# A change to a kernel

A Trainium2 kernel in Tile. Each change is traced through the code before it is run; then its result is given, and at the end why.

## The inputs

From the reference program:

~~~python
kernel_name = 'mk_seq_preln_d1_jaxref_r8_9670b2'
~~~

The reference program's inputs, by name, type and shape:

~~~text
L0_attn_x: float32 [16, 256, 128]
L0_attn_Wq: float32 [128, 128]
L0_attn_Wk: float32 [128, 128]
L0_attn_Wv: float32 [128, 128]
L0_attn_Wo: float32 [128, 128]
L0_ffn_Wqkv: float32 [6, 128, 3072]
L0_ffn_q_scale: float32 [6, 64]
L0_ffn_k_scale: float32 [6, 64]
L0_ffn_Wo: float32 [6, 1024, 128]
L0_ffn_ln_g: float32 [6, 128]
L0_ffn_ln_b: float32 [6, 128]
L0_ffn_W1: float32 [6, 128, 682]
L0_ffn_b1: float32 [6, 682]
L0_ffn_W2: float32 [6, 341, 128]
L0_ffn_b2: float32 [6, 128]
~~~

## The kernel

This version passes the check below.

~~~python
from contextlib import ExitStack
import concourse.bass as bass
import concourse.tile as tile
from concourse import mybir
from concourse._compat import with_exitstack
F32 = mybir.dt.float32
BF16 = mybir.dt.bfloat16
I32 = mybir.dt.int32
AF = mybir.ActivationFunctionType
ALU = mybir.AluOpType
AX = mybir.AxisListType
PSUM = bass.MemoryType.PSUM
NSEQ, S, E = 16, 256, 128
DEPTH = 6
HEADS = 16
DH = 64
INNER = HEADS * DH
NCH = INNER // 128
NG = HEADS // 4
WIN = 32
DI = 341
DI_PARTS = [(0, 128), (128, 128), (256, 85)]
NEG = -1.0e30
NEG2 = -(2.0**80)
C_ID, C_CEN, C_BLK, C_MEAN, C_POW = 0, 128, 256, 320, 321
C_CAUS, C_ONE, C_MASK = 325, 1349, 1350
C_ALL = 2374
V_G, V_B, V_B2, V_B1, V_QK = 0, 1, 2, 3, 9
V_ALL = 13
@with_exitstack
def tile_transformer(
    ctx: ExitStack,
    tc: tile.TileContext,
    x: bass.AP,
    wq: bass.AP,
    wk: bass.AP,
    wv: bass.AP,
    wo: bass.AP,
    f_wqkv: bass.AP,
    f_wo: bass.AP,
    f_w1: bass.AP,
    f_w2: bass.AP,
    f_vecs: bass.AP,
    consts: bass.AP,
    tables: bass.AP,
    out: bass.AP,
):
    nc = tc.nc
    P = 128
    const = ctx.enter_context(tc.tile_pool(name="const", bufs=1))
    cst = const.tile([P, C_CAUS], F32, name="cst")
    nc.sync.dma_start(cst, consts[:, 0:C_CAUS])
    ident = cst[:, C_ID : C_ID + 128]
    center = cst[:, C_CEN : C_CEN + 128]
    blk = [cst[:, C_BLK + 32 * k : C_BLK + 32 * k + 32] for k in range(2)]
    mean1 = cst[:, C_MEAN : C_MEAN + 1]
    mhalf = cst[:, C_POW : C_POW + 4]
    vecs = const.tile([P, DEPTH, V_ALL], F32, name="vecs")
    ident_b = const.tile([P, P], BF16, name="ident_b")
    nc.vector.tensor_copy(ident_b, ident)
    mask_b = const.tile([P, 2, 512], BF16, name="mask_b")
    qks = const.tile([P, DEPTH, 2, 2], F32, name="qks")
    yT = [const.tile([P, 2 * S], F32, name=f"yT_{b}") for b in range(NSEQ // 2)]
    def rsqrt(dst, src):
        n = dst.shape[-1]
        nc.gpsimd.tensor_tensor(dst, src, mhalf[:, :n], ALU.pow)
    last = {}
    engines = {e.engine for e in (nc.tensor, nc.vector, nc.scalar, nc.gpsimd)}
    def in_order(traced, pinned):
        for i in nc.cur_bb.bb.instructions[traced:]:
            if i.engine not in engines:
                continue
            if pinned and i.engine in last:
                tc.add_manual_dep(
                    i,
                    last[i.engine],
                    mybir.DependencyInfo(mybir.DependencyClass.NoSync, mybir.DependencyReason.DATA),
                    reason="in_order",
                )
            last[i.engine] = i.name
    with ExitStack() as st:
        wpool = st.enter_context(tc.tile_pool(name="w1", bufs=1))
        p4 = st.enter_context(tc.tile_pool(name="s1p4", bufs=4))
        p2 = st.enter_context(tc.tile_pool(name="s1p2", bufs=2))
        epool = st.enter_context(tc.tile_pool(name="w1e", bufs=1))
        e2 = st.enter_context(tc.tile_pool(name="s1e2", bufs=2))
        e3 = st.enter_context(tc.tile_pool(name="s1e3", bufs=3))
        ps_a = st.enter_context(tc.tile_pool(name="ps_a", bufs=6, space=PSUM))
        ps_b = st.enter_context(tc.tile_pool(name="ps_b", bufs=2, space=PSUM))
        def psum_b(name):
            return ps_b.tile([P, 512], F32, tag="b", name=name)
        x1 = [wpool.tile([P, 2, E], F32, name=f"x1_{s}") for s in range(NSEQ)]
        nc.sync.dma_start(x1[0], x[0].rearrange("(t p) e -> p t e", p=P))
        cst1 = epool.tile([P, C_ALL - C_CAUS], F32, name="cst1")
        nc.sync.dma_start(cst1, consts[:, C_CAUS:])
        one8 = cst1[:, C_ONE - C_CAUS : C_ONE - C_CAUS + 1]
        causal_b = epool.tile([P, 2, 4, P], BF16, name="causal_b")
        nc.vector.tensor_copy(causal_b, cst1[:, 0:1024].rearrange("p (a r n) -> p a r n", a=2, r=4))
        wq_sb = epool.tile([P, 512], F32, name="wq_sb")
        wk_sb = epool.tile([P, 512], F32, name="wk_sb")
        wv_sb = wpool.tile([P, E], F32, name="wv_sb")
        wo_sb = wpool.tile([P, E], F32, name="wo_sb")
        nc.scalar.dma_start(wq_sb, wq)
        nc.scalar.dma_start(wk_sb, wk)
        nc.scalar.dma_start(wv_sb, wv)
        nc.scalar.dma_start(wo_sb, wo)
        for s in range(1, NSEQ):
            nc.sync.dma_start(x1[s], x[s].rearrange("(t p) e -> p t e", p=P))
        nc.scalar.dma_start(vecs, f_vecs)
        for k in range(2):
            for half in range(2):
                for quarter in range(4):
                    r = 32 * quarter
                    col = V_QK + 2 * k + (half + quarter) % 2
                    nc.gpsimd.tensor_copy(qks[r : r + 32, :, k, half], vecs[r : r + 32, :, col])
        nc.gpsimd.tensor_copy(
            mask_b.rearrange("p a n -> p (a n)"), cst1[:, C_MASK - C_CAUS : C_MASK - C_CAUS + 1024]
        )
        vaug = [wpool.tile([P, 2, 16, 32], F32, name=f"vaug_{i}") for i in range(3)]
        for va in vaug:
            nc.gpsimd.memset(va, 0.0)
            nc.gpsimd.memset(va[:, :, :, 8:9], 1.0)
        tops = [epool.tile([P, 2, 4, 4, 32], F32, name=f"tops_{i}") for i in range(2)]
        for m in tops:
            nc.gpsimd.memset(m, 0.0)
        xns1, xnT1, q4s, k4s, q5s, exs1, o1s, ons, oTs, part = ({} for _ in range(10))
        def normed(s, tag):
            src = x1[s]
            stats = p4.tile([P, 2, 6], F32, tag="stats", name=f"st_{tag}{s}")
            mv = p4.tile([P, 2, 2], F32, tag="mv", name=f"mv_{tag}{s}")
            for t in range(2):
                nc.vector.bn_stats(stats[:, t, :], src[:, t, :])
                nc.vector.bn_aggr(mv[:, t, :], stats[:, t, :])
            var = p4.tile([P, 2], F32, tag="var", name=f"var_{tag}{s}")
            nc.vector.tensor_scalar(var, mv[:, :, 1], 1e-5, None, ALU.add)
            rstd = p4.tile([P, 2], F32, tag="rstd", name=f"rstd_{tag}{s}")
            rsqrt(rstd, var)
            xn = p2.tile([P, 2, E], F32, tag=f"xn{tag}", name=f"xn_{tag}{s}")
            for t in range(2):
                nc.gpsimd.tensor_scalar(
                    xn[:, t, :], src[:, t, :], mv[:, t, 0:1], rstd[:, t : t + 1], ALU.subtract, ALU.mult
                )
            xns1[s, tag] = xn
        def turned(s, tag):
            xn = xns1.pop((s, tag))
            if tag == "a":
                dst = xnT1[s] = p2.tile([P, S], F32, tag="xnT", name=f"xnT_{s}")
            else:
                dst = yT[s // 2][:, (s % 2) * S : (s % 2 + 1) * S]
            ps = psum_b(f"lnT_{tag}{s}")
            for t in range(2):
                nc.tensor.transpose(ps[:, t * P : (t + 1) * P], xn[:, t, :], ident)
            if tag == "a":
                nc.vector.tensor_copy(dst, ps[:, :S])
            else:
                nc.scalar.copy(dst, ps[:, :S])
        def project_qk(s, of_q):
            if of_q:
                dst = q4s[s] = e2.tile([P, 4, S], F32, tag="q4", name=f"q4_{s}")
            else:
                dst = k4s[s] = e3.tile([P, 4, S], F32, tag="k4", name=f"k4_{s}")
            w = wq_sb if of_q else wk_sb
            for gg in range(2):
                ps = psum_b(f"qk1_{s}").rearrange("p (g n) -> p g n", g=2)
                for g in range(2):
                    c = (2 * gg + g) * P
                    nc.tensor.matmul(ps[:, g, :], w[:, c : c + P], xnT1[s], start=True, stop=True)
                d = dst[:, 2 * gg : 2 * gg + 2]
                if of_q:
                    nc.scalar.copy(d, ps)
                else:
                    nc.vector.tensor_scalar(d, ps, one8, None, ALU.add)
        def project_v1(s):
            xnT = xnT1.pop(s)
            ps = psum_b(f"v1_{s}")
            for t in range(2):
                nc.tensor.matmul(ps[:, t * P : (t + 1) * P], xnT[:, t * P : (t + 1) * P], wv_sb, start=True, stop=True)
            nc.scalar.copy(
                vaug[s % 3][:, :, :, 0:8], ps[:, :S].rearrange("p (t h d) -> p t h d", t=2, d=8)
            )
        BLOCKS = ((0, 0), (1, 0), (1, 1))
        def round_of(name, down, across, a, b, masked):
            ps = [ps_a.tile([P, 512], F32, tag="a", name=f"{name}_{i}") for i in range(4)]
            if masked is not None:
                for r in range(4):
                    for i in range(4):
                        row = slice(32 * i, 32 * i + 32)
                        nc.tensor.matmul(
                            ps[i][32 * r : 32 * r + 32, :],
                            ident_b[row, row],
                            causal_b[row, masked, r].unsqueeze(1).to_broadcast([32, 4, P]),
                            start=True, stop=False, skip_group_check=True,
                        )
            for g in range(4):
                for i in range(4):
                    r = slice(32 * i, 32 * i + 32)
                    nc.tensor.matmul(
                        ps[i][:, g * P : (g + 1) * P],
                        a[r, g, down * P : (down + 1) * P],
                        b[r, g, across * P : (across + 1) * P],
                        start=masked is None,
                        stop=True,
                        skip_group_check=True,
                    )
            return ps
        def largest(s, rd):
            top = tops[s % 2]
            bq, bk = BLOCKS[rd]
            ps = round_of(f"sc1_{s}_{rd}", bq, bk, q4s[s], k4s[s], 0 if bq == bk else None)
            if rd:
                part[rd] = p2.tile([P, 4, 4], F32, tag=f"part{rd}", name=f"part_{s}_{rd}")
            for i in range(4):
                dst = part[rd][:, i, :] if rd else top[:, 0, :, i, 8]
                nc.vector.tensor_reduce(dst, ps[i].rearrange("p (g n) -> p g n", g=4), AX.X, ALU.max)
            if rd == 2:
                nc.vector.tensor_tensor(
                    top[:, 1, :, :, 8].rearrange("p g i -> p i g"), part[1], part[2], ALU.max
                )
        def lower(s):
            q4 = q4s.pop(s)
            q5 = q5s[s] = e2.tile([P, 4, S], F32, tag="q5", name=f"q5_{s}")
            for gg in range(2):
                ps = psum_b(f"mT_{s}_{gg}").rearrange("p (g n) -> p g n", g=2)
                for g in range(2):
                    for t in range(2):
                        nc.tensor.transpose(
                            ps[:, g, t * P : (t + 1) * P],
                            tops[s % 2][:, t, 2 * gg + g].rearrange("p i d -> p (i d)"),
                            ident,
                        )
                h = slice(2 * gg, 2 * gg + 2)
                nc.vector.tensor_tensor(q5[:, h], q4[:, h], ps, ALU.subtract)
        def weights(s, rd):
            bq, bk = BLOCKS[rd]
            ps = round_of(f"st1_{s}_{rd}", bk, bq, k4s[s], q5s[s], 1 if bq == bk else None)
            ex = exs1[s, rd] = p2.tile([P, 4, 4, P], F32, tag=f"ex1{rd}", name=f"ex1_{s}_{rd}")
            for i in range(4):
                nc.scalar.activation(
                    ex[:, i].rearrange("p g n -> p (g n)"), ps[i], AF.Exp, scale=float(8.0**-0.5)
                )
        def values(s, gg):
            va = vaug[s % 3]
            if gg == 0:
                o1s[s] = p2.tile([P, 4, S], F32, tag="o1", name=f"o1_{s}")
            ps = psum_b(f"po1_{s}_{gg}").rearrange("p (g n) -> p g n", g=2)
            for g in range(2):
                for rd, (bq, bk) in enumerate(BLOCKS):
                    for i in range(4):
                        nc.tensor.matmul(
                            ps[32 * i : 32 * i + 32, g, bq * P : (bq + 1) * P],
                            va[:, bk, 8 * gg + 4 * g + i, :],
                            exs1[s, rd][:, i, 2 * gg + g, :],
                            start=(bk == 0),
                            stop=(bk == bq),
                            skip_group_check=True,
                        )
            nc.scalar.copy(o1s[s][:, 2 * gg : 2 * gg + 2, :], ps)
        def divide(s):
            o_ = o1s.pop(s)
            on_ = ons[s] = p2.tile([P, 2, 16, 8], F32, tag="on", name=f"on_{s}")
            for t in range(2):
                ps = psum_b(f"ot1_{s}_{t}")
                for g in range(4):
                    nc.tensor.transpose(ps[:, g * P : (g + 1) * P], o_[:, g, t * P : (t + 1) * P], ident)
                ps = ps.rearrange("p (h d) -> p h d", d=32)
                rec = p4.tile([P, 16], F32, tag="rec1", name=f"rec1_{s}_{t}")
                nc.vector.reciprocal(rec, ps[:, :, 8])
                nc.vector.tensor_tensor(
                    on_[:, t], ps[:, :, 0:8], rec.unsqueeze(2).to_broadcast([P, 16, 8]), ALU.mult
                )
        def join(s):
            on_ = ons.pop(s)
            oT = oTs[s] = p2.tile([P, S], F32, tag="oT1", name=f"oT1_{s}")
            ps = psum_b(f"oT1_{s}")
            for t in range(2):
                nc.tensor.transpose(
                    ps[:, t * P : (t + 1) * P], on_[:, t].rearrange("p h d -> p (h d)"), ident
                )
            nc.scalar.copy(oT, ps[:, :S])
        def finish(s):
            oT = oTs.pop(s)
            ps = psum_b(f"pr1_{s}")
            for t in range(2):
                c = slice(t * P, (t + 1) * P)
                nc.tensor.matmul(ps[:, c], oT[:, c], wo_sb, start=True, stop=True)
            nc.vector.tensor_tensor(
                x1[s], ps[:, :S].rearrange("p (t e) -> p t e", t=2), x1[s], ALU.add
            )
            nc.sync.dma_start(out[s].rearrange("(t p) e -> p t e", p=P), x1[s])
        def on(s, f, *a):
            if 0 <= s < NSEQ:
                f(s, *a)
        for s in range(-3, NSEQ + 3):
            traced = len(nc.cur_bb.bb.instructions)
            on(s, largest, 0)
            on(s - 2, values, 0)
            on(s - 2, values, 1)
            on(s - 1, weights, 0)
            on(s - 2, divide)
            on(s + 2, turned, "a")
            on(s - 3, normed, "b")
            on(s, largest, 1)
            on(s + 1, project_qk, True)
            on(s - 1, weights, 1)
            on(s + 1, project_qk, False)
            on(s + 3, normed, "a")
            on(s, largest, 2)
            on(s + 1, project_v1)
            on(s - 2, join)
            on(s - 3, turned, "b")
            on(s - 1, weights, 2)
            on(s, lower)
            on(s - 2, finish)
            in_order(traced, True)
    with ExitStack() as st:
        p4 = st.enter_context(tc.tile_pool(name="p4", bufs=4))
        wpool = st.enter_context(tc.tile_pool(name="w2", bufs=1))
        p1 = st.enter_context(tc.tile_pool(name="p1", bufs=1))
        p2 = st.enter_context(tc.tile_pool(name="p2", bufs=2))
        p3 = st.enter_context(tc.tile_pool(name="p3", bufs=3))
        e2 = st.enter_context(tc.tile_pool(name="e2", bufs=2))
        e6 = st.enter_context(tc.tile_pool(name="e6", bufs=6))
        f5 = st.enter_context(tc.tile_pool(name="f5", bufs=5))
        f4 = st.enter_context(tc.tile_pool(name="f4", bufs=4))
        f2 = st.enter_context(tc.tile_pool(name="f2", bufs=2))
        fpool = st.enter_context(tc.tile_pool(name="f1", bufs=1))
        ps_o = st.enter_context(tc.tile_pool(name="ps_o", bufs=4, space=PSUM))
        ps_s = st.enter_context(tc.tile_pool(name="ps_s", bufs=2, space=PSUM))
        def psum2(name):
            return ps_s.tile([P, 2, 512], F32, tag="s", name=name)
        def psum1(name):
            return ps_o.tile([P, 512], F32, tag="o", name=name)
        vn = [wpool.tile([P, 2, NG, 2, DH], F32, name=f"vn_{u}") for u in range(2)]
        vs = [wpool.tile([P, 2, NG, 2, DH], F32, name=f"vs_{u}") for u in range(2)]
        def block(r, h):
            return 4 * (r // 2) + 2 * h + r % 2
        W = {}
        def load_qk(l, g):
            w = fpool.tile([P, 2, 2, P], F32, tag=f"wqk{g}", name=f"wqk_{l}_{g}")
            src = f_wqkv[l][:, : 2 * INNER].rearrange("p (k h t d) -> p k t h d", k=2, t=2, d=32)
            for k in range(2):
                for t in range(2):
                    nc.sync.dma_start(
                        w[:, k, t, :].rearrange("p (i d) -> p i d", d=32), src[:, k, t, 4 * g : 4 * g + 4, :]
                    )
            W["qk", g] = w
        def load_tables(l):
            ab = f2.tile([P, 2, 2, 2, S], F32, tag="ab", name=f"ab_{l}")
            nc.sync.dma_start(ab.rearrange("p k f t n -> p (k f t) n"), tables)
            for k in range(2):
                nc.gpsimd.tensor_tensor(
                    ab[:, k],
                    ab[:, k],
                    qks[:, l, k, :].unsqueeze(1).unsqueeze(3).to_broadcast([P, 2, 2, S]),
                    ALU.mult,
                )
            W["ab", l] = ab
        def load_v(l):
            W["v"] = wpool.tile([P, 2, NG, 2, DH], F32, tag="wv", name=f"wv_{l}")
            src = f_wqkv[l][:, 2 * INNER :].rearrange("p (g u y) -> p u g y", g=NG, u=2)
            for u in range(2):
                nc.sync.dma_start(W["v"][:, u].rearrange("p g x d -> p g (x d)"), src[:, u])
        def load_out(l):
            w = wpool.tile([P, 2, 4, E], F32, tag="wout", name=f"wout_{l}")
            for x in range(2):
                for g in range(2):
                    nc.sync.dma_start(
                        w[64 * x : 64 * x + 64, g],
                        f_wo[l].rearrange("(g x i d) e -> g x d i e", g=2, x=2, i=4, d=DH)[g, x],
                    )
            W["out"] = w
        def load_glu(l):
            w1 = wpool.tile([P, 2 * DI], F32, tag="w1", name=f"w1_{l}")
            nc.sync.dma_start(w1, f_w1[l])
            w2 = wpool.tile([P, 3, E], F32, tag="w2", name=f"w2_{l}")
            for i, (a, n) in enumerate(DI_PARTS):
                nc.sync.dma_start(w2[:n, i, :], f_w2[l][a : a + n, :])
            W["1"], W["2"] = w1, w2
        xs, sq2s, t12s, sq, tq, us, rn, kbs, ao, sims, exs, aTs, pos, xns, hs = ({} for _ in range(15))
        def shifted(dst, s):
            y = yT[s // 2][:, (s % 2) * S : (s % 2 + 1) * S]
            nc.gpsimd.tensor_copy(dst[0:64, :], y[0:64, :])
            nc.gpsimd.memset(dst[64:128, 0:1], 0.0)
            nc.gpsimd.tensor_copy(dst[64:128, 1:S], y[64:128, 0 : S - 1])
        def shift(n):
            xs[n] = f4.tile([P, S], F32, tag="xs", name=f"xs_{n}")
            shifted(xs[n], n % NSEQ)
        def proj_qk(n, g, k):
            l, s = divmod(n, NSEQ)
            if s == 0 and k == 0:
                load_qk(l, g)
                if g == 0:
                    load_tables(l)
            if k == 0:
                sq2s[n, g] = e2.tile([P, 2, 2, S], F32, tag="sq2", name=f"sq2_{n}_{g}")
                t12s[n, g] = e2.tile([P, 2, 2, 2, S], F32, tag="t12", name=f"t12_{n}_{g}")
            sq2, t12 = sq2s[n, g], t12s[n, g]
            ps = psum1(f"qk_{n}_{g}_{k}")
            for t in range(2):
                nc.tensor.matmul(ps[:, t * S : t * S + S], W["qk", g][:, k, t, :], xs[n], start=True, stop=True)
            nc.scalar.activation(sq2[:, k].rearrange("p t n -> p (t n)"), ps, AF.Square)
            nc.vector.tensor_tensor(
                t12[:, k].rearrange("p f t n -> p f (t n)"),
                ps.unsqueeze(1).to_broadcast([P, 2, 2 * S]),
                W["ab", l][:, k].rearrange("p f t n -> p f (t n)"),
                ALU.mult,
            )
            if k == 1:
                sq[n, g] = f5.tile([P, 2, S], F32, tag="sq", name=f"sq_{n}_{g}")
                tq[n, g] = e6.tile([P, 2, 2, S], F32, tag="tq", name=f"tq_{n}_{g}")
                nc.gpsimd.tensor_tensor(sq[n, g], sq2[:, :, 0, :], sq2[:, :, 1, :], ALU.add)
                for t in range(2):
                    nc.gpsimd.tensor_tensor(tq[n, g][:, t], t12[:, :, 0, t, :], t12[:, :, 1, 1 - t, :], ALU.add)
        def norms(n):
            ps = psum1(f"n_{n}")
            for k in range(2):
                for g in range(NG):
                    nc.tensor.matmul(
                        ps[32 * g : 32 * g + 32, :S], blk[k], sq[n, g][:, k], start=(k == 0), stop=(k == 1)
                    )
            n2 = p2.tile([P, 2, 2, 64], F32, tag="n2", name=f"n2_{n}")
            nc.scalar.copy(n2, ps[:, :S].rearrange("p (a h m) -> p h a m", a=2, h=2))
            return n2
        def roots(n, n2):
            ps = psum1(f"nT_{n}").rearrange("p (h g m) -> p h g m", h=4, g=4)
            for h in range(2):
                nc.tensor.transpose(
                    ps[:, h].rearrange("p g m -> p (g m)"), n2[:, h].rearrange("p a m -> p (a m)"), ident
                )
            x = p2.tile([P, 2, NG, 8], F32, tag="nx", name=f"nx_{n}")
            nc.vector.tensor_scalar(x, ps[:, 0:2, :, 0:8], 1e-24, None, ALU.max)
            y = p3.tile([P, 2, NG, 8], F32, tag="rn", name=f"rn_{n}")
            x_, y_ = (v.rearrange("p h g m -> p (h g m)") for v in (x, y))
            nc.vector.tensor_scalar(y_.bitcast(I32), x_.bitcast(I32), -0.5, 1597463007.0, ALU.mult, ALU.add)
            for _ in range(3):
                z = p4.tile([P, 64], F32, tag="nz", name=f"nz_{n}")
                nc.vector.tensor_tensor(z, x_, y_, ALU.mult)
                nc.vector.scalar_tensor_tensor(z, z, -0.5, y_, ALU.mult, ALU.mult)
                nc.vector.scalar_tensor_tensor(y_, z, 1.5, y_, ALU.add, ALU.mult)
            rn[n] = y
            kb = p1.tile([P, 2, NG, P], F32, tag="kb", name=f"kb_{n}")
            nc.gpsimd.tensor_copy(
                kb.rearrange("p h g (i d) -> p (h g) i d", d=32),
                y.rearrange("p h g m -> p (h g) m")[:, :, 4:8].unsqueeze(3).to_broadcast([P, 8, 4, 32]),
            )
            kbs[n] = kb
        def spread_k(n, j):
            ps = bcs[n, j] = psum1(f"bc_{n}_{j}").rearrange("p (g n) -> p g n", g=2)
            for g in range(2):
                for h in range(2):
                    nc.tensor.transpose(
                        ps[:, g].rearrange("p (a h m) -> p h a m", a=2, h=2)[:, h], kbs[n][:, h, 2 * j + g, :], ident
                    )
        def norm_k(n, j):
            if j == 0:
                for u in range(2):
                    us[n, u] = p3.tile([P, NG, 2, S], F32, tag="us", name=f"us_{n}_{u}")
            ps = bcs.pop((n, j))
            for a in range(2):
                g = 2 * j + a
                t4 = tq.pop((n, g))
                k = t4[:, :, 1]
                nc.vector.tensor_tensor(k, k, ps[:, a].unsqueeze(1).to_broadcast([P, 2, S]), ALU.mult)
                for u in range(2):
                    nc.sync.dma_start(us[n, u][:, g], t4[64 * u : 64 * u + 64])
        def proj_v(n, u, c):
            l, s = divmod(n, NSEQ)
            if u == 0 and c == 0 and s == 0:
                load_v(l)
            ps = psum1(f"v_{n}_{u}_{c}")
            nc.tensor.matmul(
                ps, xs[n][:, P * c : P * c + P], W["v"][:, u].rearrange("p g x d -> p (g x d)"), start=True, stop=True
            )
            v, w = vn[u], vs[u]
            if n == 0 and c == 0:
                nc.gpsimd.memset(w[0:WIN, 0], 0.0)
            nc.scalar.copy(v[:, c].rearrange("p g x d -> p (g x d)"), ps)
            nc.sync.dma_start(w[WIN:P, c], v[0 : P - WIN, c])
            if c == 0:
                nc.sync.dma_start(w[0:WIN, 1], v[P - WIN : P, 0])
        def masks(n, u):
            ps = sims[n, u] = psum2(f"sim_{n}_{u}")
            for r in range(4):
                for x in range(2):
                    w = 2 * x + r % 2
                    row = slice(32 * w, 32 * w + 32)
                    nc.tensor.matmul(
                        ps[WIN * r : WIN * r + WIN, x, :],
                        ident_b[row, row],
                        mask_b[row, 0 if r == 0 else 1, :],
                        start=True,
                        stop=False,
                        skip_group_check=True,
                    )
        def sim(n, u, g):
            ps, qk = sims[n, u], us[n, u]
            for h in range(2):
                for r in range(4):
                    c = block(r, h)
                    first = WIN if c == 0 else 0
                    col = 128 * g + 64 * h
                    for x in range(2):
                        part = slice(64 * x, 64 * x + 64)
                        nc.tensor.matmul(
                            ps[WIN * r : WIN * r + WIN, x, col + first : col + 64],
                            qk[part, g, 0, WIN * c : WIN * c + WIN],
                            qk[part, g, 1, WIN * (c - 1) + first : WIN * (c + 1)],
                            start=False,
                            stop=True,
                            skip_group_check=True,
                        )
        def soften(n, i):
            ps = sims[n, i // 2][:, i % 2]
            sm = p3.tile([P, NG, 2, 64], F32, tag="sm", name=f"sm_{n}_{i}")
            nc.vector.tensor_tensor(
                sm,
                ps.rearrange("p (g h k) -> p g h k", g=NG, h=2),
                rn[n].rearrange("p h g m -> p g h m")[:, :, :, i].unsqueeze(3).to_broadcast([P, NG, 2, 64]),
                ALU.mult,
            )
            seg = sm.rearrange("p g h k -> p (g h) k")
            mx = p4.tile([P, 8], F32, tag="mx", name=f"mx_{n}_{i}")
            nc.vector.tensor_reduce(mx, seg, AX.X, ALU.max)
            nc.gpsimd.tensor_tensor(seg, seg, mx.unsqueeze(2).to_broadcast([P, 8, 64]), ALU.subtract)
            sms[n, i] = sm
        def power(n, i):
            sm = sms.pop((n, i))
            ex = p4.tile([P, NG, P], F32, tag="ex", name=f"ex_{n}_{i}")
            nc.scalar.activation(ex.rearrange("p g k -> p (g k)"), sm.rearrange("p g h k -> p (g h k)"), AF.Exp)
            exs[n, i] = ex
        def share(n, i):
            seg = exs[n, i].rearrange("p g (h k) -> p (g h) k", h=2)
            rec = p4.tile([P, 8], F32, tag="rec", name=f"rec_{n}_{i}")
            nc.vector.tensor_reduce(rec, seg, AX.X, ALU.add)
            nc.vector.reciprocal(rec, rec)
            on = nc.vector if i == 1 else nc.gpsimd
            on.tensor_tensor(seg, seg, rec.unsqueeze(2).to_broadcast([P, 8, 64]), ALU.mult)
        def attn_T(n, i):
            ex = exs.pop((n, i))
            ps = psum1(f"aT_{n}_{i}").rearrange("p (g n) -> p g n", g=NG)
            for g in range(NG):
                nc.tensor.transpose(ps[:, g, :], ex[:, g], ident)
            aT = p3.tile([P, NG, P], F32, tag="aT", name=f"aT_{n}_{i}")
            nc.scalar.copy(aT, ps)
            aTs[n, i] = aT
        def attn_v(n, i):
            aT = aTs.pop((n, i))
            u, x = divmod(i, 2)
            if x == 0:
                pos[n, u] = psum2(f"po_{n}_{u}").rearrange("p h (x g m) -> p h x g m", x=2, g=2)
                ao[n, u] = p1.tile([P, 2, 2, 2, P], F32, tag=f"ao{u}", name=f"ao_{n}_{u}")
            po = pos[n, u]
            for g in range(2):
                for r in range(4):
                    v = (vs, vn)[r % 2][u]
                    for y in range(2):
                        for h in range(2):
                            nc.tensor.matmul(
                                po[DH * y : DH * y + DH, h, x, g, WIN * r : WIN * r + WIN],
                                v[64 * h : 64 * h + 64, r // 2, 2 * g + y, x, :],
                                aT[64 * h : 64 * h + 64, 2 * g + y, WIN * r : WIN * r + WIN],
                                start=True,
                                stop=True,
                                skip_group_check=True,
                            )
            nc.scalar.copy(ao[n, u][:, x], po[:, :, x])
        def project_out(n, u):
            l, s = divmod(n, NSEQ)
            if s == 0 and u == 0:
                load_out(l)
            a = ao.pop((n, u))
            ps = psum1(f"wo_{n}_{u}")
            for j in range(4):
                g, x = divmod(j, 2)
                nc.tensor.matmul(
                    ps[:, :S].rearrange("p (h m) -> p h m", h=2), W["out"][:, g, 2 * u + x, :], a[:, x, :, g, :],
                    start=(j == 0), stop=(j == 3)
                )
            y = yT[s // 2][:, (s % 2) * S : (s % 2 + 1) * S].rearrange("p (a h m) -> p h a m", a=2, h=2)
            nc.vector.tensor_tensor(y, ps[:, :S].rearrange("p (h a m) -> p h a m", h=2, a=2), y, ALU.add)
        x2s, bcs, sms = {}, {}, {}
        def glu_shift(m):
            b = m % 8
            x2 = x2s[m] = p1.tile([P, 2 * S], F32, tag="gl", name=f"x2_{m}")
            for i in range(2):
                shifted(x2[:, i * S : (i + 1) * S], 2 * b + i)
        def glu_center(m):
            x2 = x2s.pop(m)
            ps = psum1(f"cen_{m}")
            nc.tensor.matmul(ps, center, x2, start=True, stop=True)
            sq2 = p1.tile([P, 2 * S], F32, tag="h1", name=f"fsq_{m}")
            nc.scalar.activation(sq2, ps, AF.Square)
            xc = p1.tile([P, 2 * S], F32, tag="h2", name=f"xc_{m}")
            nc.scalar.copy(xc, ps)
            xns[m] = sq2, xc
        def glu_var(m):
            sq2, xc = xns[m]
            pv = psum1(f"pv_{m}")
            for t in range(4):
                nc.tensor.matmul(pv[:, t : t + 1], sq2[:, t * P : (t + 1) * P], mean1, start=True, stop=True)
            var = p4.tile([P, 4], F32, tag="var", name=f"var_{m}")
            nc.vector.tensor_scalar(var, pv[:, :4], 1e-5, None, ALU.add)
            rstd = p4.tile([P, 4], F32, tag="rstd", name=f"rstd_{m}")
            rsqrt(rstd, var)
            xns[m] = rstd, xc
        def glu_norm(m):
            l = m // 8
            rstd, xc = xns[m]
            ps = psum1(f"rs_{m}")
            for t in range(4):
                nc.tensor.matmul(
                    ps[:, t * P : (t + 1) * P],
                    rstd[:, t : t + 1].to_broadcast([P, P]),
                    ident,
                    start=True,
                    stop=True,
                    is_transpose=True,
                )
            xn = p1.tile([P, 2 * S], F32, tag="xn", name=f"xn_{m}")
            nc.vector.tensor_tensor(xn, ps, xc, ALU.mult)
            nc.gpsimd.tensor_scalar(xn, xn, vecs[:, l, V_G : V_G + 1], vecs[:, l, V_B : V_B + 1], ALU.mult, ALU.add)
            xns[m] = xn
        def glu_part(mm, i):
            l = mm // 8
            if mm % 8 == 0 and i == 0:
                load_glu(l)
            xn = xns[mm]
            a, m = DI_PARTS[i]
            pg, ph = psum1(f"hg_{mm}_{i}"), psum1(f"ha_{mm}_{i}")
            nc.tensor.matmul(pg[:m], W["1"][:, DI + a : DI + a + m], xn, start=True, stop=True)
            nc.tensor.matmul(ph[:m], W["1"][:, a : a + m], xn, start=True, stop=True)
            g = p1.tile([P, 2 * S], F32, tag="gl", name=f"g_{mm}_{i}")
            nc.scalar.activation(g[:m], pg[:m], AF.Gelu, bias=vecs[:m, l, V_B1 + 3 + i : V_B1 + 4 + i])
            h = p1.tile([P, 2 * S], F32, tag=f"h{i}", name=f"h_{mm}_{i}")
            nc.vector.scalar_tensor_tensor(
                h[:m], ph[:m], vecs[:m, l, V_B1 + i : V_B1 + i + 1], g[:m], ALU.add, ALU.mult
            )
            hs[mm, i] = h
        def glu_out(mm):
            l, b = divmod(mm, 8)
            ps = psum1(f"w2_{mm}")
            for i, (a, m) in enumerate(DI_PARTS):
                nc.tensor.matmul(ps, W["2"][:m, i, :], hs[mm, i][:m], start=(i == 0), stop=(i == 2))
            nc.vector.scalar_tensor_tensor(yT[b], ps, vecs[:, l, V_B2 : V_B2 + 1], yT[b], ALU.add, ALU.add)
        def leave(s):
            ps = psum1(f"fin_{s}")
            for t in range(2):
                c0 = (s % 2) * S + t * P
                nc.tensor.transpose(ps[:, t * P : (t + 1) * P], yT[s // 2][:, c0 : c0 + P], ident)
            res = p2.tile([P, 2, E], F32, tag="res", name=f"res_{s}")
            nc.sync.dma_start(res, out[s].rearrange("(t p) e -> p t e", p=P))
            nc.vector.tensor_tensor(res, ps[:, :S].rearrange("p (t e) -> p t e", t=2), res, ALU.add)
            nc.sync.dma_start(out[s].rearrange("(t p) e -> p t e", p=P), res)
        N = DEPTH * NSEQ
        def has(n):
            return 0 <= n < N
        def do(n, f, *a):
            if has(n):
                f(n, *a)
        n2s = {}
        def sums(n):
            n2s[n] = norms(n)
        def half(n, u):
            even = n % 2 == 0
            m = n // 2 - 1 if even else (n - 3) // 2
            glu = lambda m: 0 <= m < N // 2
            i, j = 2 * u, 2 * u + 1
            b, bu = (n, 0) if u else (n - 1, 1)
            bi, bj = 2 * bu, 2 * bu + 1
            do(b, share, bi)
            do(b, share, bj)
            do(n, sim, u, 0)
            do(n, sim, u, 1)
            for k in range(2):
                do(n + 2, proj_qk, i, k)
            if u == 0:
                do(n + 1, sums)
            else:
                do(n + 1, spread_k, 1)
                do(n + 1, norm_k, 1)
                if not even and glu(m):
                    glu_norm(m)
            do(n, sim, u, 2)
            do(n, sim, u, 3)
            do(n, soften, i)
            do(n, soften, j)
            do(n - 1, project_out, u)
            if u:
                do(n + 3, shift)
                if even and glu(m):
                    glu_shift(m)
            elif has(n + 1):
                roots(n + 1, n2s.pop(n + 1))
            do(b, attn_T, bi)
            do(b, attn_T, bj)
            do(n, proj_v, u, 0)
            do(b, attn_v, bi)
            if not even and u == 0 and glu(m):
                glu_center(m)
            do(n + 2, proj_qk, j, 0)
            if even and u == 0 and glu(m - 1):
                glu_part(m - 1, 2)
            if not even and glu(m):
                if u == 0:
                    glu_var(m)
                else:
                    glu_part(m, 0)
                    glu_part(m, 1)
            do(n + 2, proj_qk, j, 1)
            if u == 0:
                do(n + 1, spread_k, 0)
                do(n + 1, norm_k, 0)
            do(n, power, i)
            do(n, power, j)
            do(b, attn_v, bj)
            do(*((n, masks, 1) if u == 0 else (n + 1, masks, 0)))
            if even and u and glu(m - 1):
                glu_out(m - 1)
                if m - 1 >= (DEPTH - 1) * 8:
                    leave(2 * ((m - 1) % 8))
                    leave(2 * ((m - 1) % 8) + 1)
            do(n, proj_v, u, 1)
        do(0, shift)
        last.clear()
        for n in range(-2, N + 3):
            for u in range(2):
                traced = len(nc.cur_bb.bb.instructions)
                half(n, u)
                in_order(traced, 0 <= n < N)
def _constants():
    import numpy as np
    c = np.zeros((128, C_ALL), np.float32)
    c[:, C_ID : C_ID + 128] = np.eye(128, dtype=np.float32)
    c[:, C_CEN : C_CEN + 128] = np.eye(128, dtype=np.float32) - np.float32(1 / 128)
    tri = np.where(np.arange(128)[None, :] > np.arange(128)[:, None], NEG, 0.0)
    tri = np.stack([tri, tri.T]).reshape(2, 4, 32, 128).transpose(2, 0, 1, 3).reshape(32, 1024)
    c[:, C_CAUS : C_CAUS + 1024] = np.tile(tri, (4, 1))
    q, k = np.arange(WIN)[:, None], np.arange(2 * WIN)[None, :]
    m = np.where((q + WIN - k >= 0) & (q + WIN - k <= WIN), 0.0, NEG2).astype(np.float32)
    mask = np.zeros((4, WIN, 2, 4, 2, 2 * WIN), np.float32)
    mask[:] = m[None, :, None, None, None, :]
    mask[:, :, 0, :, 0, :WIN] = NEG2
    c[:, C_MASK : C_MASK + 1024] = mask.reshape(128, 1024)
    for i in range(4):
        for part in range(2):
            c[32 * i : 32 * i + 32, C_BLK + 32 * part + 4 * part + i] = 1.0
    c[:, C_MEAN] = 1 / 128
    for i in range(4):
        c[32 * i + 8, C_ONE] = 1.0
    c[:, C_POW : C_POW + 4] = -0.5
    half = np.arange(0, DH, 2, dtype=np.float32)
    inv_freq = np.float32(1.0) / np.float32(10000.0) ** (half / np.float32(DH))
    t = np.arange(S, dtype=np.float32)
    freqs = t[:, None] * inv_freq[None, :]
    base = (half + np.float32(0.4 * DH)) / np.float32(1.4 * DH)
    power = (t - S // 2) / np.float32(16)
    scale = base[None, :] ** power[:, None]
    i = np.arange(128) % 32
    cos, sin, sc = np.cos(freqs).T[i], np.sin(freqs).T[i], scale.T[i]
    qc, qs, kc, ks = 8 * cos * sc, 8 * sin * sc, cos / sc, sin / sc
    tables = np.stack([qc, qc, qs, -qs, kc, kc, ks, -ks], 1).astype(np.float32)
    return c, np.ascontiguousarray(tables)
def kernel(**inputs):
    import numpy as np
    import concourse.bacc as bacc
    from concourse.bass_utils import run_bass_kernel_spmd
    a = {k: np.asarray(v) for k, v in inputs.items()}
    def heads_apart(w):
        p = np.zeros((E, 16, 32), w.dtype)
        p[:, :, :8] = w.T.reshape(E, 16, 8)
        return p.reshape(E, 512)
    vecs = np.zeros((128, DEPTH, V_ALL), np.float32)
    vecs[:, :, V_G] = a["L0_ffn_ln_g"].T
    vecs[:, :, V_B] = a["L0_ffn_ln_b"].T
    vecs[:, :, V_B2] = a["L0_ffn_b2"].T
    b1 = a["L0_ffn_b1"]
    for part in range(2):
        for i, (o, n) in enumerate(DI_PARTS):
            vecs[:n, :, V_B1 + 3 * part + i] = b1[:, part * DI + o : part * DI + o + n].T
    feat = np.arange(128) % 64
    turned = (feat + 32) % 64
    for i, (name, idx) in enumerate((("q", feat), ("q", turned), ("k", feat), ("k", turned))):
        vecs[:, :, V_QK + i] = a[f"L0_ffn_{name}_scale"][:, idx].T
    consts, tables = _constants()
    arrays = {
        "x": a["L0_attn_x"],
        "wq": heads_apart(a["L0_attn_Wq"]),
        "wk": heads_apart(a["L0_attn_Wk"]),
        "wv": a["L0_attn_Wv"].T,
        "wo": a["L0_attn_Wo"].T,
        "f_wqkv": a["L0_ffn_Wqkv"],
        "f_wo": a["L0_ffn_Wo"],
        "f_w1": a["L0_ffn_W1"],
        "f_w2": a["L0_ffn_W2"],
        "f_vecs": vecs,
        "consts": consts,
        "tables": tables,
    }
    nc = bacc.Bacc("TRN2", target_bir_lowering=False, num_devices=1)
    in_map, args = {}, []
    for name, v in arrays.items():
        v = np.ascontiguousarray(v)
        in_map[f"in_{name}_dram"] = v
        args.append(nc.dram_tensor(f"in_{name}_dram", v.shape, F32, kind="ExternalInput").ap())
    args.append(nc.dram_tensor("out_0_dram", (NSEQ, S, E), F32, kind="ExternalOutput").ap())
    with tile.TileContext(nc) as tc:
        tile_transformer(tc, *args)
    r = run_bass_kernel_spmd(nc, [in_map], core_ids=[0])
    return r.results[0]["out_0_dram"]
~~~

## The check

Each version is built for the chip and then run in the instruction-level simulator with its race detector on. The run must end, and the outputs must be finite and agree with the reference within bounds. A version can fail by a data race, a semaphore race, a deadlock, NaN or inf, wrong values, a read of memory that it has not written, or a refusal by the build. The simulator fills memory that was never written with NaN and refuses most reads of bytes that still belong to an earlier tile. Tile gives a tile its slot at its first write; tiles of one tag take their slots in the order in which the code first writes them, while other ready work may be reordered; a deadlock over slots is found when the kernel is built.

## Change 1, to the kernel above

~~~diff
--- before.py
+++ after.py
@@ -64,6 +64,12 @@
     def rsqrt(dst, src):
         n = dst.shape[-1]
         nc.gpsimd.tensor_tensor(dst, src, mhalf[:, :n], ALU.pow)
+    def newton(y, x, z):
+        nc.vector.tensor_scalar(y.bitcast(I32), x.bitcast(I32), -0.5, 1597463007.0, ALU.mult, ALU.add)
+        for _ in range(3):
+            nc.vector.tensor_tensor(z, x, y, ALU.mult)
+            nc.vector.scalar_tensor_tensor(z, z, -0.5, y, ALU.mult, ALU.mult)
+            nc.vector.scalar_tensor_tensor(y, z, 1.5, y, ALU.add, ALU.mult)
     last = {}
     engines = {e.engine for e in (nc.tensor, nc.vector, nc.scalar, nc.gpsimd)}
     def in_order(traced, pinned):
@@ -134,10 +140,14 @@
             var = p4.tile([P, 2], F32, tag="var", name=f"var_{tag}{s}")
             nc.vector.tensor_scalar(var, mv[:, :, 1], 1e-5, None, ALU.add)
             rstd = p4.tile([P, 2], F32, tag="rstd", name=f"rstd_{tag}{s}")
-            rsqrt(rstd, var)
             xn = p2.tile([P, 2, E], F32, tag=f"xn{tag}", name=f"xn_{tag}{s}")
+            last_ones = tag == "b" and s >= NSEQ - 3
+            if last_ones:
+                newton(rstd, var, p4.tile([P, 2], F32, tag="rz", name=f"rz_{s}"))
+            else:
+                rsqrt(rstd, var)
             for t in range(2):
-                nc.gpsimd.tensor_scalar(
+                (nc.vector if last_ones else nc.gpsimd).tensor_scalar(
                     xn[:, t, :], src[:, t, :], mv[:, t, 0:1], rstd[:, t : t + 1], ALU.subtract, ALU.mult
                 )
             xns1[s, tag] = xn
@@ -431,12 +441,7 @@
             nc.vector.tensor_scalar(x, ps[:, 0:2, :, 0:8], 1e-24, None, ALU.max)
             y = p3.tile([P, 2, NG, 8], F32, tag="rn", name=f"rn_{n}")
             x_, y_ = (v.rearrange("p h g m -> p (h g m)") for v in (x, y))
-            nc.vector.tensor_scalar(y_.bitcast(I32), x_.bitcast(I32), -0.5, 1597463007.0, ALU.mult, ALU.add)
-            for _ in range(3):
-                z = p4.tile([P, 64], F32, tag="nz", name=f"nz_{n}")
-                nc.vector.tensor_tensor(z, x_, y_, ALU.mult)
-                nc.vector.scalar_tensor_tensor(z, z, -0.5, y_, ALU.mult, ALU.mult)
-                nc.vector.scalar_tensor_tensor(y_, z, 1.5, y_, ALU.add, ALU.mult)
+            newton(y_, x_, p4.tile([P, 64], F32, tag="nz", name=f"nz_{n}"))
             rn[n] = y
             kb = p1.tile([P, 2, NG, P], F32, tag="kb", name=f"kb_{n}")
             nc.gpsimd.tensor_copy(
@@ -579,35 +584,42 @@
             y = yT[s // 2][:, (s % 2) * S : (s % 2 + 1) * S].rearrange("p (a h m) -> p h a m", a=2, h=2)
             nc.vector.tensor_tensor(y, ps[:, :S].rearrange("p (h a m) -> p h a m", h=2, a=2), y, ALU.add)
         x2s, bcs, sms = {}, {}, {}
+        def which(m):
+            if isinstance(m, tuple):
+                return m[0] // 8, m[0] % 8, m[1] * S, S, f"{m[0]}_{m[1]}"
+            return m // 8, m % 8, 0, 2 * S, str(m)
         def glu_shift(m):
-            b = m % 8
-            x2 = x2s[m] = p1.tile([P, 2 * S], F32, tag="gl", name=f"x2_{m}")
-            for i in range(2):
-                shifted(x2[:, i * S : (i + 1) * S], 2 * b + i)
+            _, b, c0, w, name = which(m)
+            x2 = x2s[m] = p1.tile([P, 2 * S], F32, tag="gl", name=f"x2_{name}")[:, :w]
+            for i in range(w // S):
+                shifted(x2[:, i * S : (i + 1) * S], 2 * b + c0 // S + i)
         def glu_center(m):
             x2 = x2s.pop(m)
-            ps = psum1(f"cen_{m}")
+            _, _, _, w, name = which(m)
+            ps = psum1(f"cen_{name}")[:, :w]
             nc.tensor.matmul(ps, center, x2, start=True, stop=True)
-            sq2 = p1.tile([P, 2 * S], F32, tag="h1", name=f"fsq_{m}")
+            sq2 = p1.tile([P, 2 * S], F32, tag="h1", name=f"fsq_{name}")[:, :w]
             nc.scalar.activation(sq2, ps, AF.Square)
-            xc = p1.tile([P, 2 * S], F32, tag="h2", name=f"xc_{m}")
+            xc = p1.tile([P, 2 * S], F32, tag="h2", name=f"xc_{name}")[:, :w]
             nc.scalar.copy(xc, ps)
             xns[m] = sq2, xc
         def glu_var(m):
             sq2, xc = xns[m]
-            pv = psum1(f"pv_{m}")
-            for t in range(4):
+            _, _, _, w, name = which(m)
+            nt = w // P
+            pv = psum1(f"pv_{name}")
+            for t in range(nt):
                 nc.tensor.matmul(pv[:, t : t + 1], sq2[:, t * P : (t + 1) * P], mean1, start=True, stop=True)
-            var = p4.tile([P, 4], F32, tag="var", name=f"var_{m}")
-            nc.vector.tensor_scalar(var, pv[:, :4], 1e-5, None, ALU.add)
-            rstd = p4.tile([P, 4], F32, tag="rstd", name=f"rstd_{m}")
+            var = p4.tile([P, 4], F32, tag="var", name=f"var_{name}")[:, :nt]
+            nc.vector.tensor_scalar(var, pv[:, :nt], 1e-5, None, ALU.add)
+            rstd = p4.tile([P, 4], F32, tag="rstd", name=f"rstd_{name}")[:, :nt]
             rsqrt(rstd, var)
             xns[m] = rstd, xc
         def glu_norm(m):
-            l = m // 8
+            l, _, _, w, name = which(m)
             rstd, xc = xns[m]
-            ps = psum1(f"rs_{m}")
-            for t in range(4):
+            ps = psum1(f"rs_{name}")[:, :w]
+            for t in range(w // P):
                 nc.tensor.matmul(
                     ps[:, t * P : (t + 1) * P],
                     rstd[:, t : t + 1].to_broadcast([P, P]),
@@ -616,32 +628,42 @@
                     stop=True,
                     is_transpose=True,
                 )
-            xn = p1.tile([P, 2 * S], F32, tag="xn", name=f"xn_{m}")
+            xn = p1.tile([P, 2 * S], F32, tag="xn", name=f"xn_{name}")[:, :w]
             nc.vector.tensor_tensor(xn, ps, xc, ALU.mult)
             nc.gpsimd.tensor_scalar(xn, xn, vecs[:, l, V_G : V_G + 1], vecs[:, l, V_B : V_B + 1], ALU.mult, ALU.add)
             xns[m] = xn
         def glu_part(mm, i):
-            l = mm // 8
-            if mm % 8 == 0 and i == 0:
+            l, b, _, w, name = which(mm)
+            if b == 0 and i == 0:
                 load_glu(l)
             xn = xns[mm]
             a, m = DI_PARTS[i]
-            pg, ph = psum1(f"hg_{mm}_{i}"), psum1(f"ha_{mm}_{i}")
+            pg, ph = psum1(f"hg_{name}_{i}")[:, :w], psum1(f"ha_{name}_{i}")[:, :w]
             nc.tensor.matmul(pg[:m], W["1"][:, DI + a : DI + a + m], xn, start=True, stop=True)
             nc.tensor.matmul(ph[:m], W["1"][:, a : a + m], xn, start=True, stop=True)
-            g = p1.tile([P, 2 * S], F32, tag="gl", name=f"g_{mm}_{i}")
+            g = p1.tile([P, 2 * S], F32, tag="gl", name=f"g_{name}_{i}")[:, :w]
             nc.scalar.activation(g[:m], pg[:m], AF.Gelu, bias=vecs[:m, l, V_B1 + 3 + i : V_B1 + 4 + i])
-            h = p1.tile([P, 2 * S], F32, tag=f"h{i}", name=f"h_{mm}_{i}")
+            h = p1.tile([P, 2 * S], F32, tag=f"h{i}", name=f"h_{name}_{i}")[:, :w]
             nc.vector.scalar_tensor_tensor(
                 h[:m], ph[:m], vecs[:m, l, V_B1 + i : V_B1 + i + 1], g[:m], ALU.add, ALU.mult
             )
             hs[mm, i] = h
         def glu_out(mm):
-            l, b = divmod(mm, 8)
-            ps = psum1(f"w2_{mm}")
+            l, b, c0, w, name = which(mm)
+            ps = psum1(f"w2_{name}")[:, :w]
             for i, (a, m) in enumerate(DI_PARTS):
                 nc.tensor.matmul(ps, W["2"][:m, i, :], hs[mm, i][:m], start=(i == 0), stop=(i == 2))
-            nc.vector.scalar_tensor_tensor(yT[b], ps, vecs[:, l, V_B2 : V_B2 + 1], yT[b], ALU.add, ALU.add)
+            y = yT[b][:, c0 : c0 + w]
+            nc.vector.scalar_tensor_tensor(y, ps, vecs[:, l, V_B2 : V_B2 + 1], y, ALU.add, ALU.add)
+        def glu_all(m):
+            glu_shift(m)
+            glu_center(m)
+            glu_var(m)
+            glu_norm(m)
+            for i in range(3):
+                glu_part(m, i)
+            glu_out(m)
+            leave(2 * (m[0] % 8) + m[1])
         def leave(s):
             ps = psum1(f"fin_{s}")
             for t in range(2):
@@ -663,7 +685,7 @@
         def half(n, u):
             even = n % 2 == 0
             m = n // 2 - 1 if even else (n - 3) // 2
-            glu = lambda m: 0 <= m < N // 2
+            glu = lambda m: 0 <= m < N // 2 - 1
             i, j = 2 * u, 2 * u + 1
             b, bu = (n, 0) if u else (n - 1, 1)
             bi, bj = 2 * bu, 2 * bu + 1
@@ -685,6 +707,8 @@
             do(n, soften, i)
             do(n, soften, j)
             do(n - 1, project_out, u)
+            if n == N and u:
+                glu_all((N // 2 - 1, 1))
             if u:
                 do(n + 3, shift)
                 if even and glu(m):
@@ -695,6 +719,9 @@
             do(b, attn_T, bj)
             do(n, proj_v, u, 0)
             do(b, attn_v, bi)
+            if n == N - 1 and u:
+                do(n, power, i)
+                do(n, power, j)
             if not even and u == 0 and glu(m):
                 glu_center(m)
             do(n + 2, proj_qk, j, 0)
@@ -710,23 +737,26 @@
             if u == 0:
                 do(n + 1, spread_k, 0)
                 do(n + 1, norm_k, 0)
-            do(n, power, i)
-            do(n, power, j)
+            if n < N - 1 or u == 0:
+                do(n, power, i)
+                do(n, power, j)
             do(b, attn_v, bj)
             do(*((n, masks, 1) if u == 0 else (n + 1, masks, 0)))
-            if even and u and glu(m - 1):
+            if even and u == (n < N) and glu(m - 1):
                 glu_out(m - 1)
                 if m - 1 >= (DEPTH - 1) * 8:
                     leave(2 * ((m - 1) % 8))
                     leave(2 * ((m - 1) % 8) + 1)
             do(n, proj_v, u, 1)
+            if n == N and u == 0:
+                glu_all((N // 2 - 1, 0))
         do(0, shift)
         last.clear()
         for n in range(-2, N + 3):
             for u in range(2):
                 traced = len(nc.cur_bb.bb.instructions)
                 half(n, u)
-                in_order(traced, 0 <= n < N)
+                in_order(traced, -1 <= n < N)
 def _constants():
     import numpy as np
     c = np.zeros((128, C_ALL), np.float32)
~~~

### Trace

1. The hunks in diff order.
 - `newton(y, x, z)` is added: seven Vector operations on caller tiles.
 - `normed`: for tag "b" and `s >= 13`, `newton` replaces `rsqrt`, with a new tag `rz` in `s1p4`; the two `tensor_scalar` calls that write `xn` move from gpsimd to vector.
 - `roots`: the inline iteration becomes a `newton` call, with one `nz` tile in place of three.
 - `which` is added, and the glu functions take an int (width 512) or a tuple (pair, half; width 256). Tags gl, h0, h1, h2, xn, var, rstd and o are touched.
 - `glu_all` is added.
 - `half`: the bound of `glu` becomes 47, `glu_all` runs at n = 96, power moves for n = 95 with u = 1, and `glu_out` moves to u = 0 at n = 96.
 - The pinned range starts at n = -1.

2. `newton` arithmetic. `z = x*y`, then `z = (z*-0.5)*y`, then `y = (z+1.5)*y`: the same three lines and the same seed as the removed block. Is one z for three rounds harmful? Each round first writes all of z from x and y, and every read of z follows on Vector. The Trainium skill (VectorE page) warns that a read after a write on the same engine needs a semaphore; Tile tracks the access history of these tiles and emits it. In-place operands overlap element for element, in fp32. x is never written. Closed.

3. `newton` in stage 1. `rstd` and `var` are `[P, 2]` F32, and `rz` is `[P, 2]`. `var` is written by `nc.vector.tensor_scalar(var, mv[:, :, 1], 1e-5, ...)` beforehand, so it is positive. The seed call writes all of `rstd` before any read. `y.bitcast(I32)` is now called on a tile instead of a rearranged view; other view methods are called directly on tiles here (`mx.unsqueeze(2)`, `mask_b.rearrange`), but no printed line shows `bitcast` on one. A small doubt remains. Accuracy: a seed off by a few percent squares down over three rounds to fp32 level, also where the fp32 ALU rounds the integer seed. Growth is 4 slots of 8 bytes before padding, too small for a space sum.

4. The moved `tensor_scalar` on Vector: source `x1[s]` in SBUF, scalars `mv[:, t, 0:1]` and `rstd[:, t:t+1]`, both fp32 `[P, 1]`, and subtract then mult. These are legal for Vector, and the two pointer scalars share a dtype. `xn` is created before `newton` but first written after it; its slot (`xnb`, 2) goes by the write. The s loop reaches 18, so `normed(15, "b")` runs and `turned(15, "b")` follows in the same trip. `x1[15]` got its final value in `finish(15)` at s = 17. Closed.

5. The glu functions with an int. m = 46: `which` gives (5, 6, 0, 512, "46"). `range(w // S)` is 2, `nt` is 4, and `yT[b][:, 0:512]` is all of it. Identical work to before. `load_glu` fires when `b == 0 and i == 0`, the same as `mm % 8 == 0`.

6. The glu functions with tuples. (47, 0) gives l = 5, b = 7, c0 = 0, w = 256; (47, 1) gives c0 = 256. `shifted(x2[:, 0:256], 14 + c0 // 256)` reads sequence 14 or 15. The center matmul fills `ps[:, :256]`, and both readers take exactly 256 columns. `pv` has 2 columns written and `pv[:, :nt]` read. `var` and `rstd` are cut to 2, and `rsqrt` uses `mhalf[:, :2]`. Two transposes fill `rs` columns 0:256, and the multiply reads 256. Does any read reach the unwritten half of a tile? `g[:m]`, `h[:m]`, `pg[:m]` and `hs[mm, i][:m]` are all slices of the `[:, :w]` views, so none does. `yT[7][:, c0 : c0 + 256]` is updated, and `leave(14)` or `leave(15)` transposes just those columns.

7. Are the inputs final? Sequence 14 is n = 94: `project_out(94, 0)` and `(94, 1)` run at n = 95. `glu_all((47, 0))` is at the end of n = 96, u = 0. Sequence 15 is n = 95: `project_out(95, 0)` runs at n = 96, u = 0, and `project_out(95, 1)` at n = 96, u = 1, immediately before `glu_all((47, 1))`. Its `ao[95, 1]` comes from `attn_v(95, 2)` and `attn_v(95, 3)` in n = 96, u = 0, where `b, bu = (n - 1, 1)`. Complete.

8. Coverage of the pairs. n = 94, u = 1: `glu_shift(46)`. n = 95: center and var in u = 0; norm and parts 0, 1 in u = 1. n = 96, u = 0: part 2, since `glu(46)` holds. `u == (n < N)` is `0 == False`, so `glu_out(46)` runs there, after part 2, then `leave(12)` and `leave(13)`. For n < 96 it means u = 1 as before. m = 47 is refused at n = 96, 97 and 98, so pair 47 is handled only by `glu_all`, once per half. Nothing is dropped or doubled.

9. Slots with bufs=1 at n = 96. `x2_47_0` takes gl after `g_46_2`, whose last reader is the part 2 multiply. `fsq_47_0` takes h1 after `h_46_1`, and `xc_47_0` takes h2 after `h_46_2`, both last read by `glu_out(46)`. Is that traced earlier? Yes: `glu_out(46)` stands before `do(n, proj_v, u, 1)`, and `glu_all((47, 0))` after it. Inside, part 1 takes h1 after `glu_var` read fsq, and part 2 takes h2 after `glu_norm` read xc. The second `glu_all` begins after all readers of the first. The o tag has 4 slots; the most held together is pg and ph. Every slot waits only on earlier trace, so no cycle forms.

10. Power at n = 95, u = 1. `sms[95, 2]` and `sms[95, 3]` come from `soften` earlier in the half. Tag ex has 4 slots; `attn_T(95, 0)` and `attn_T(95, 1)` are traced before the move. The later calls are skipped by `n < N - 1 or u == 0`, so `sms.pop` runs once per key. n = 95, u = 0 keeps its place. Closed.

11. Pinning n = -1. Could a fixed order block a slot? Edges run only backwards in trace, so they form no cycle on their own. tq (6): four tiles of n = 0, then (1,0) and (1,1) make six; `norm_k(0, 0)` releases two before `proj_qk(1, 2, 1)`. sq (5): four plus (1,0) is five, and `sums(0)` comes before `proj_qk(1, 1, 1)`. us has 3 slots and only two are taken; kb has one tile. xs (4): xs_0, xs_1 and xs_2. Feasible in trace order.

12. The DRAM tensor `out`: `leave` reads `out[s]`, written in stage 1, and writes it back. Rows 14 and 15 are each touched by one `leave`, with the same dependency shape as the others; `res` has two slots and each is drained by its store.

13. Weighing. No fault was found. The riskiest new access is the reuse of h1 and h2 by `glu_center((47, 0))`, closed by `glu_out(46)` moving to u = 0 through `u == (n < N)`. What remains is `bitcast` on a bare tile and unseen scheduler behaviour around the new pins. The forecast is a pass.

Verdict before the run: it passes the check (chance of passing: 88 in 100).

### Result

The version passed the check. It also gave the right result on a Trainium2 chip.

## Why change 1 passed

A near version deadlocked:

~~~text
DeadlockException: Deadlock detected!
Tile res_12_58245 (needed by I-58246, InstDMACopy from kernel.py::673) is waiting for a slot of tag 'res' of pool 'p2' (bufs=2); all of that tag's slots are held by res_14_58078, res_15_58233.
Tile fsq_47_0_58029 (needed by I-58030, InstActivation from kernel.py::602) is waiting for a slot of tag 'h1' of pool 'p1' (bufs=1); all of that tag's slots are held by h_46_1_57970.
If the tiles on a line above must be live at the same time, raise bufs= for their tag or give some of them another tag.
  line 834, in kernel: with tile.TileContext(nc) as tc:
~~~

From that version to this one:

~~~diff
--- before.py
+++ after.py
@@ -708,6 +708,6 @@
             do(n, soften, j)
             do(n - 1, project_out, u)
-            if n == N:
-                glu_all((N // 2 - 1, u))
+            if n == N and u:
+                glu_all((N // 2 - 1, 1))
             if u:
                 do(n + 3, shift)
@@ -743,5 +743,5 @@
             do(b, attn_v, bj)
             do(*((n, masks, 1) if u == 0 else (n + 1, masks, 0)))
-            if even and u and glu(m - 1):
+            if even and u == (n < N) and glu(m - 1):
                 glu_out(m - 1)
                 if m - 1 >= (DEPTH - 1) * 8:
@@ -749,4 +749,6 @@
                     leave(2 * ((m - 1) % 8) + 1)
             do(n, proj_v, u, 1)
+            if n == N and u == 0:
+                glu_all((N // 2 - 1, 0))
         do(0, shift)
         last.clear()
~~~

The place most open to failure is n = 96, where `glu_all((47, 0))` reuses bufs=1 tags that pair 46 still needs. Its `fsq_47_0` takes tag `h1`, held by `h_46_1`, whose only reader is the matmul loop of `glu_out(46)`.

In this version `even and u == (n < N)` puts `glu_out(46)`, `leave(12)` and `leave(13)` in u = 0. `glu_all((47, 0))` comes after `do(n, proj_v, u, 1)`, so every slot it needs is freed by work written earlier.

The near version called `glu_all((N // 2 - 1, u))` right after `project_out`, before part 2 of pair 46 and before its `glu_out` in u = 1. The message names the result: `fsq_47_0` waits for `h1`, held by `h_46_1`. `leave(12)` also came after both calls of `glu_all`, so `res_12` found its two slots held by `res_14` and `res_15`. Those likely could not drain, since `leave(14)` needs the result of pair 47.

The deciding rule, from the check's text and the message: tiles of one tag take slots in written order, and a full tag must be released without later-written tiles that themselves wait behind the blocked one. The near version gives no program for a chip; this one also ran correctly on one.

The trace in hindsight. The forecast was right. Step 9 decided it: `glu_out(46)` "stands before" `glu_all((47, 0))`, so `h_46_1` is released in time. Step 8 supplies the trip values, and step 12 touches the `res` tag, the message's other tag, without spelling out the order 12, 13, 14, 15.

Step 1 is false in "seven Vector operations": `newton` issues one `tensor_scalar` and three rounds of three, ten in all. The verdict does not rest on it.

The pass settles two doubts: step 3's `bitcast` on a bare tile is accepted by the build, and step 13's "unseen scheduler behaviour around the new pins" gave no deadlock.

To carry over. When a change brings a later item's work forward through tags with bufs=1, check for each tag that the last reader of the earlier item's tile is written before the later item's first write, and that tiles in other tags keep the same item order.
